# A change to a kernel

A Trainium2 kernel in raw Bass. Each change is traced through the code before it is run; then its result is given, and at the end why.

## The inputs

From the reference program:

~~~python
kernel_name = 'mk_decoder_postln_d2_seqx_r8_329c3f'
~~~

The reference program's inputs, by name, type and shape:

~~~text
x: float32 [32, 128, 128]
ctx_1024: float32 [32, 120, 128]
mask_1x1xSxS2_fk1: float32 [1, 1, 128, 120]
mask_Bx1xSxS2_ff0: float32 [32, 1, 128, 120]
L0_attn_Wq: float32 [128, 128]
L0_attn_Wk: float32 [128, 128]
L0_attn_Wv: float32 [128, 128]
L0_attn_Wc: float32 [128, 128]
L0_attn_terrace_mix: float32 [64]
L0_attn_index_decays: float32 [16, 64]
L0_attn_mega_decays: float32 [16]
L0_xattn_Wq: float32 [128, 128]
L0_xattn_bq: float32 [128]
L0_xattn_Wk: float32 [128, 128]
L0_xattn_bk: float32 [128]
L0_xattn_Wv: float32 [128, 128]
L0_xattn_bv: float32 [128]
L0_xattn_Wo: float32 [128, 128]
L0_xattn_bo: float32 [128]
L0_ffn_router_w: float32 [128, 8]
L0_ffn_w1: float32 [8, 128, 352]
L0_ffn_v1: float32 [8, 128, 352]
L0_ffn_w2: float32 [8, 352, 128]
L0_ffn_bias: float32 [128]
L1_attn_w_qkv: float32 [384, 128]
L1_attn_w_conv1: float32 [128]
L1_xattn_wq: float32 [128, 16, 8]
L1_xattn_wk: float32 [128, 16, 8]
L1_xattn_wv: float32 [128, 16, 8]
L1_xattn_wo: float32 [16, 8, 128]
L1_ffn_weight: float8_e4m3fn [128, 128]
L1_ffn_weight_scale: float32 []
L1_ffn_bias: float32 [128]
~~~

## The kernel

This version passes the check below. Parts that the changes do not touch are left out, as marked.

~~~python
from contextlib import ExitStack
import numpy as np
import concourse.bass as bass
from concourse import mybir
ALU = mybir.AluOpType
ACT = mybir.ActivationFunctionType
AX = mybir.AxisListType
F32 = mybir.dt.float32
F16 = mybir.dt.float16
I32 = mybir.dt.int32
U8 = mybir.dt.uint8
NSEQ, S, D, S2 = 32, 128, 128, 120
H, DH, SEG = 16, 8, 64
NB = 4
NG = NSEQ // NB
NJ, NQ = 4, 4
TERM = 32
NE, FF = 8, 352
CH = [(e, q, min(128, FF - 128 * q)) for e in range(NE) for q in range(3)]
POSITIONS = [("A", 0), ("A", 1), ("A", 2), ("A", 3), ("E", 0), ("E", 1), ("B", 0), ("E", 2), ("B", 1), ("E", 3),
             ("B", 2), ("B", 3)]
STEPS = len(POSITIONS)
E_LATE = 2
LAST = NG + E_LATE
TAIL = 5
CHUNKS_AT = {}
for _c, _at in enumerate([(5, p) for p in (1, 2, 3)] +
                         [(s, p) for s in range(6, 12) for p in ((0, 1, 2, 3) if s % 2 == 0 else (1, 2, 3))]):
    CHUNKS_AT[_at] = _c
assert len(CHUNKS_AT) == len(CH)
AGENT_PE = {(0, 2): (1,), (0, 3): (2,), (1, 0): (3,), (1, 1): (4,), (1, 3): (5,), (2, 0): (6,), (2, 1): (7,),
            (2, 2): (8,), (3, 0): (9, 10, 11)}
AGENT_DVE = {(0, 3): (2,), (1, 0): (3,), (1, 1): (4,), (1, 2): ("softmax c",), (1, 3): (5,), (2, 0): (6,),
             (2, 1): (7,), (2, 2): (8,), (2, 3): ("softmax n",), (3, 0): (9, 10, 11)}
NEG = -1000000000.0
EPS = 1e-5
DEEP = 6
PBUF = 4
WQ, WK, WV, WO = range(4)
def reach(eng, sem, value):
    if isinstance(value, int) and value <= 0:
        return
    eng.wait_ge(sem, value)
# ... lines 44 to 47 left out
    before = 2 * NB * min(i, NG) + NB * max(0, i - E_LATE)
    return ab, e, before, before % STEPS
def slot_at(i, p):
    if p < 0:
        return slot_at(i - 1, p + STEPS) if not isinstance(i, int) or i > 0 else None
    ab, e, before, mod = turn_of(i)
    here = {"A": ab, "B": ab, "E": e}
    st, b = POSITIONS[p]
    if not here[st]:
        return None
    rank = sum(here[s] for s, _ in POSITIONS[:p])
    return st, b, (i - E_LATE if st == "E" else i), before + rank, (mod + rank) % STEPS
def others_of(i):
    if not isinstance(i, int):
        return i - 1, i - 2, i - 3
    return [i - late if 0 <= i - late < NG else None for late in (1, 2, 3)]
def program(eng, step):
    for i in range(3):
        for p in range(STEPS):
            step(i, p)
    with eng.Fori(3, NG) as i:
        for p in range(STEPS):
            step(i, p)
    for i in range(NG, LAST + 1):
        for p in range(STEPS if i < LAST else TAIL):
            step(i, p)
def decoder(nc, x_d, ctx_d, mask0_d, mask1_d, w_d, bias_d, terrace_d, decay_d, mega_d, rw_d, w1_d, v1_d,
            w2_d, conv_d, w8_d, wscale_d, ident_d, causal_d, block_d, lower_d, out_d):
    with ExitStack() as ctx:
        def sb(name, shape, dt=F32):
            return ctx.enter_context(nc.sbuf_tensor(name, shape, dt))
        def ps(name):
            return ctx.enter_context(nc.psum_tensor(name, [128, 512], F32))
        def sem(name):
            return ctx.enter_context(nc.semaphore(name))
# ... lines 83 to 86 left out
        pA, pB, pY = ps("pA"), ps("pB"), ps("pY")
# ... lines 88 to 94 left out
        bias = sb("bias", [128, 6, 128])
# ... lines 96 to 116 left out
        xc = sb("xc", [128, NB, 128])
        xd = sb("xd", [128, NB, 128])
        xe = sb("xe", [128, NB, 128])
# ... lines 120 to 131 left out
        P = sb("P", [128, PBUF, NJ, NQ, 128])
# ... lines 133 to 159 left out
        G = sb("G", [128, 2, 512])
        Hh = sb("Hh", [128, 2, 512])
        yw = sb("yw", [128, 2, NB, 128])
        acc = sb("acc", [128, NB, 128])
        facc = sb("facc", [128, NB, 128])
# ... lines 165 to 169 left out
        dcol = sb("dcol", [128, 8, NB])
# ... lines 171 to 173 left out
        fsc = sb("fsc", [128, 4, NB])
# ... lines 175 to 197 left out
        s_gst, s_gmv, s_gve, s_grs, s_gln = ({s: sem(f"s_{n}{s}") for s in "CDF"}
                                             for n in ("gst", "gmv", "gve", "grs", "gln"))
        s_dpe, s_ddve, s_dact = sem("s_dpe"), sem("s_ddve"), sem("s_dact")
        s_fpe, s_fdve, s_fact = sem("s_fpe"), sem("s_fdve"), sem("s_fact")
        block = ctx.enter_context(nc.Block())
        def mw(st):
            return S if st == "A" else S2
        wbase = {"A": 0, "B": 4, "E": 8}
        x_of = {"A": x0, "B": xa, "E": xd}
        dst_of = {"A": xa, "B": xb, "E": xe}
        RTD = 12
        DPE, DDVE, DACT = 11, 22, 4
        FDVE = 14
        @block.sync
        def _(sp):
            def load_x(n):
                reach(sp, s_ln["A"], NB * n)
                sp.dma_start(x0[:], x_d[bass.ds(n * NB, NB)].rearrange("b t d -> t b d")).then_inc(s_x, 16)
            def load_ctxB(n):
                reach(sp, s_ln["B"], NB * n)
                sp.dma_start(ctxB[0:S2], ctx_d[bass.ds(n * NB, NB)].rearrange("b t d -> t b d")).then_inc(s_ctxB, 16)
            def load_E(n):
                reach(sp, s_ln["E"], NB * n)
                sp.dma_start(ctxE[0:S2], ctx_d[bass.ds(n * NB, NB)].rearrange("b t d -> t b d")).then_inc(s_ctxE, 16)
                sp.dma_start(mask1[:], mask1_d[bass.ds(n * NB, NB)].rearrange("b o t m -> t (b o) m")).then_inc(s_mask1, 16)
            def store(n):
                sp.wait_ge(s_gln["F"], NB * n + NB)
                sp.dma_start(out_d[bass.ds(n * NB, NB)].rearrange("b t d -> t b d"), yout[:]).then_inc(s_out, 16)
            reach(sp, s_setup_pool, 1)
            sp.dma_start(w[:], w_d.rearrange("m p c -> p m c")).then_inc(s_w, 16)
            for dst, src in (
                (ident[:], ident_d), (causal[:], causal_d), (block_diag[:], block_d), (lower[:], lower_d),
                (bias[:].rearrange("p m c -> p (m c)"), bias_d.partition_broadcast(128)),
                (mask0[:], mask0_d[0, 0]), (mix[0:SEG, 0:1], terrace_d), (mix[SEG:128, 0:1], terrace_d),
                (decay[:], decay_d), (mega[:], mega_d.partition_broadcast(SEG)), (rw[:], rw_d), (conv[:], conv_d),
                (w8raw[:], w8_d), (wscale[:], wscale_d.partition_broadcast(128)),
                (wtmp[:, 0], w1_d.rearrange("e d f -> d e f")), (wtmp[:, 1], v1_d.rearrange("e d f -> d e f")),
                (w2[:, :, 0, :], w2_d[:, 0:128, :].rearrange("e p d -> p e d")),
                (w2[:, :, 1, :], w2_d[:, 128:256, :].rearrange("e p d -> p e d")),
                (w2[0:96, :, 2, :], w2_d[:, 256:352, :].rearrange("e p d -> p e d")),
            ):
                sp.dma_start(dst, src).then_inc(s_const, 16)
            load_x(0)
            for i in range(3):
                if i == E_LATE:
                    load_E(0)
                load_ctxB(i)
                load_x(i + 1)
            with sp.Fori(3, NG - 1) as i:
                load_E(i - E_LATE)
                store(i - 3)
                load_ctxB(i)
                load_x(i + 1)
            load_E(NG - 3)
            store(NG - 4)
            load_ctxB(NG - 1)
            for i in range(NG, LAST + 1):
                if i < LAST:
                    load_E(i - E_LATE)
                store(i - 3)
            sp.wait_ge(s_out, 16 * NG)
        n_const = 16 * 19
        @block.tensor
        def _(pe):
# ... lines 262 to 266 left out
            m16 = pM[:].bitcast(F16)
            def front_xT(slot):
                st, b, n, k, u = slot
                if st == "A":
                    pe.wait_ge(s_x, (n + 1) * 16)
                elif st == "B":
                    pe.wait_ge(s_ln["A"], n * NB + (b + 1))
                    pe.wait_ge(s_ctxB, (n + 1) * 16)
                else:
                    pe.wait_ge(s_gln["D"], n * NB + (b + 1))
                    pe.wait_ge(s_ctxE, (n + 1) * 16)
                reach(pe, s_splitT_ev, k)
                last = pe.transpose(pM[:, 0:128], x_of[st][:, b, :], ident[:])
                if st != "A":
                    last = pe.transpose(pM[:, 128:256], (ctxB if st == "B" else ctxE)[:, b, :], ident[:])
                last.then_inc(s_xT, 1)
            def front_proj(slot):
                st, b, n, k, u = slot
                pe.wait_ge(s_xT_ev, k + 1)
                base = wbase[st]
                wr = w[:].rearrange("p m c -> p (m c)")
                if st == "A":
                    pe.matmul(pM[:, 0:384], xcT[:, 0, :], wr[:, 0:384], start=True, stop=True)
                    last = pe.matmul(pM[:, 384:448], w[:, base + WQ, :], xcT[:, 0, SEG:128], start=True, stop=True)
                else:
                    pe.matmul(pM[:, 0:128], xcT[:, 0, :], w[:, base + WQ, :], start=True, stop=True)
                    last = pe.matmul(pM[:, 128:384], xcT[:, 1, :], wr[:, (base + WK) * 128:(base + WO) * 128],
                                     start=True, stop=True)
                last.then_inc(s_proj, 1)
            def scores_split(slot):
                st, b, n, k, u = slot
                pe.wait_ge(s_split, k + 1)
                pe.wait_ge(s_proj_ev, 2 * k + 2)
                if st == "A":
                    pe.wait_ge(s_qT_ev, n * NB + (b + 1))
                for r in range(2):
                    for g in range(NQ):
                        c = (r * NQ + g) * 128
                        last = pe.transpose(m16[:, c:c + 128],
                                            split[:, u % 2, r, NQ * g:NQ * g + NQ].rearrange("p j t d -> p (j t d)"),
                                            ident16[:])
                last.then_inc(s_splitT, 1)
            def scores(slot, j):
                st, b, n, k, u = slot
                if j == 0:
                    pe.wait_ge(s_splitT_ev, k + 1)
                reach(pe, s_max, 4 * k + (j - 1))
                r0 = TERM * j
                for g in range(NQ):
                    last = pe.matmul(pS[j % 2][:, 128 * g:128 * g + mw(st)], splitT[r0:r0 + 24, u % 2, 0, g, :],
                                     splitT[r0:r0 + 24, u % 2, 1, g, 0:mw(st)], start=True, stop=True)
                last.then_inc(s_score, 1)
            def probs_T(slot, j):
                st, b, n, k, u = slot
                pe.wait_ge(s_exp, 4 * k + (j + 1))
                reach(pe, s_PTl, 4 * k + j)
                for g in range(NQ):
                    last = pe.transpose(pT[0:mw(st), 128 * g:128 * g + 128], P[:, u % PBUF, j, g, 0:mw(st)], ident[:])
                last.then_inc(s_PT, 1)
            def values(slot):
# ... lines 327 to 336 left out
                last.then_inc(s_pv, 1)
            def back_pcs(slot):
                st, b, n, k, u = slot
                if st != "A":
                    return
                pe.wait_ge(s_rll, n * NB + (b + 1))
                pe.wait_ge(s_pcl, n * NB + (b + 1))
                pe.wait_ge(s_yo, k + 1)
                for h in range(H):
                    x = NQ * (h % NJ) + h // NJ
                    hi, lo = (t[:, b % 2, x:x + 2, :].rearrange("p x c -> p (x c)") for t in (pch, pcl))
                    pe.matmul(pO[:, h:h + 1], hi, carry_h[:, h:h + 1], start=True, stop=False)
                    pe.matmul(pO[:, h:h + 1], hi, carry_l[:, h:h + 1], start=False, stop=False)
                    last = pe.matmul(pO[:, h:h + 1], lo, carry_h[:, h:h + 1], start=False, stop=True)
                last.then_inc(s_pcs, 1)
            def back_kv(slot):
                st, b, n, k, u = slot
                if st != "A":
                    return
                pe.wait_ge(s_vp, 2 * (n * NB + (b + 1)))
                pe.matmul(pO[:, 0:128], qk32[0:SEG, u % DEEP, 1, :], vp[:], start=True, stop=True)
                pe.matmul(pO[SEG:128, 128:128 + H], ones[0:SEG, 0:SEG], pcs[:], start=True, stop=True).then_inc(s_kv, 1)
            def back_lin(slot):
                st, b, n, k, u = slot
                if st != "A":
                    return
                pe.wait_ge(s_kvm, 2 * (n * NB + (b + 1)))
                pe.matmul(pO[SEG:128, 0:128], qT32[:, u % DEEP, :], kvm[:], start=True, stop=True).then_inc(s_lin, 1)
            def back_yT(slot):
                st, b, n, k, u = slot
                pe.wait_ge(s_yo, k + 1)
                if st == "A":
                    pe.wait_ge(s_y, n * NB + (b + 1))
                pe.transpose(pO[:, 0:128], yo[:, u % 2, :], ident[:]).then_inc(s_yT, 1)
            def back_out(slot):
                st, b, n, k, u = slot
                pe.wait_ge(s_yT_ev, k + 1)
                pe.matmul(pO[:, 0:128], yT[:], w[:, wbase[st] + WO, :], start=True, stop=True).then_inc(s_proj_out, 1)
            def ffn_xT(n):
                pe.wait_ge(s_ln["B"], NB * (n + 1))
                for b in range(NB):
                    last = pe.transpose(pA[:, 128 * b:128 * b + 128], xb[:, b, :], ident[:])
                last.then_inc(s_gT, 1)
# ... lines 380 to 397 left out
            def ffn_chunk(n, c):
                e, q, m = CH[c]
                for bank, hi, lo, done, free in ((pA, w1h, w1l, s_gate, s_gelu), (pB, v1h, v1l, s_val, s_h)):
                    if c == 0:
                        pe.wait_ge(s_gT_ev, 2 * n + 2)
                        pe.wait_ge(s_gTl, n + 1)
                        if bank is pB:
                            reach(pe, s_fdve, FDVE * (n - 2) + 9)
                    else:
                        pe.wait_ge(free, n * len(CH) + c)
                    fs = slice(128 * q, 128 * q + m)
                    pe.matmul(bank[0:m, :], hi[:, e, fs], gTh[:], start=True, stop=False)
                    pe.matmul(bank[0:m, :], hi[:, e, fs], gTl[:], start=False, stop=False)
                    pe.matmul(bank[0:m, :], lo[:, e, fs], gTh[:], start=False, stop=True).then_inc(done, 1)
                if c >= 1:
                    ffn_out(n, c - 1)
            def agent(n, part):
                def each(out, lhs, rhs):
                    for b in range(NB):
                        last = pe.matmul(out(b), lhs(b), rhs(b), start=True, stop=True)
                    last.then_inc(s_dpe, 1)
                needs = {2: None, 3: 1, 4: 3, 5: 6, 6: 7, 7: 8, 8: 9, 9: 12, 10: 13, 11: 14}
                col = lambda b: pY[:, b:b + 1]
                if part == 1:
                    pe.wait_ge(s_gln["C"], NB * (n + 1))
                    for b in range(NB):
                        last = pe.transpose(pA[:, 128 * b:128 * b + 128], xc[:, b, :], ident[:])
                    last.then_inc(s_dpe, 1)
                    return
                if part == 2:
                    pe.wait_ge(s_dact, DACT * n + 1)
                else:
                    pe.wait_ge(s_ddve, DDVE * n + needs[part])
                if part == 2:
                    each(col, lambda b: dT[:, b, :], lambda b: u_col[:])
                elif part == 3:
                    each(col, lambda b: xc[:, b, :], lambda b: dcol[:, 0, b:b + 1])
                elif part == 4:
                    pe.matmul(pY[0:NB, 0:128], dcol[:, 1, :], w[:, 13, :], start=True, stop=True).then_inc(s_dpe, 1)
                elif part == 5:
                    pe.matmul(pY[:, 0:NB], drow[:, 1, :], ident[0:NB, 0:NB], start=True, stop=True).then_inc(s_dpe, 1)
                elif part == 6:
                    pe.matmul(pY[:, 0:NB], w[:, 14, :], dcol[:, 2, :], start=True, stop=True).then_inc(s_dpe, 1)
                elif part == 7:
                    each(col, lambda b: dT[:, b, :], lambda b: dcol[:, 3, b:b + 1])
                elif part == 8:
                    pe.transpose(pY[0:NB, 0:128], dcol[:, 4, :], ident[:]).then_inc(s_dpe, 1)
                elif part == 9:
                    pe.matmul(pY[:, 0:NB], drow[:, 3, :], ident[0:NB, 0:NB], start=True, stop=True).then_inc(s_dpe, 1)
                elif part == 10:
                    each(col, lambda b: xc[:, b, :], lambda b: dcol[:, 5, b:b + 1])
                elif part == 11:
                    each(lambda b: pB[:, 128 * b:128 * b + 128],
                         lambda b: dcol[:, 6, b:b + 1].to_broadcast([128, 128]), lambda b: w[:, 15, :])
            def fp8_xT(n):
                pe.wait_ge(s_fdve, FDVE * n + 8)
                for b in range(NB):
                    last = pe.transpose(pA[:, 128 * b:128 * b + 128], fq[:, 2, b, :], ident[:])
                last.then_inc(s_fpe, 1)
            def fp8_product(n, after_agent):
                pe.wait_ge(s_fact, n + 1)
                if after_agent:
                    pe.wait_ge(s_ddve, DDVE * (n + 1) + 18)
                for b in range(NB):
                    last = pe.matmul(pB[:, 128 * b:128 * b + 128], f16T[:, b, :], w8[:], start=True, stop=True)
                last.then_inc(s_fpe, 1)
            def between(i, p, place):
                nC, nD, nF = others_of(i)
                at = (p, place)
                if nD is not None:
                    if at == (0, 0):
                        ffn_out(nD, len(CH) - 1)
                    if at in AGENT_PE:
                        for part in AGENT_PE[at]:
                            agent(nD, part)
                if nF is not None:
                    if at == (3, 2):
                        fp8_xT(nF)
                    if at == (3, 3):
                        fp8_product(nF, nD is not None)
                if nC is not None:
                    if at == (4, 3):
                        ffn_xT(nC)
                    if at == (5, 0):
                        ffn_router(nC)
                    if at in CHUNKS_AT:
                        ffn_chunk(nC, CHUNKS_AT[at])
            def step(i, p):
                f, g, v, b = (slot_at(i, p - lag) for lag in (0, 1, 3, 4))
                if b: values(b)
                if g: scores_split(g)
                if v: probs_T(v, 0)
                between(i, p, 0)
                if b: back_pcs(b)
                if f: front_xT(f)
                if g:
                    scores(g, 0)
                    scores(g, 1)
                if v: probs_T(v, 1)
                if b: back_kv(b)
                between(i, p, 1)
                if f: front_proj(f)
                if b: back_lin(b)
                if v: probs_T(v, 2)
                if g: scores(g, 2)
                if b: back_yT(b)
                between(i, p, 2)
                if g: scores(g, 3)
                if v: probs_T(v, 3)
                if b: back_out(b)
                between(i, p, 3)
            program(pe, step)
        @block.scalar
        def _(act):
# ... lines 512 to 515 left out
            act.activation(ident16[:], ident[:], ACT.Copy).then_inc(s_setup_act, 1)
            def front_xT(slot):
                st, b, n, k, u = slot
                act.wait_ge(s_xT, k + 1)
                reach(act, s_proj, k)
                width = 1 if st == "A" else 2
                act.activation(xcT[:, 0:width, :], pM[:, 0:128 * width].rearrange("p (a c) -> p a c", a=width),
                               ACT.Copy).then_inc(s_xT_ev, 1)
            def front_proj(slot):
                st, b, n, k, u = slot
                if st == "B":
                    return
                act.wait_ge(s_proj, k + 1)
                reach(act, s_proj_out, k - DEEP + 1)
                act.activation(qk32[:, u % DEEP].rearrange("p a c -> p (a c)"), pM[:, 0:256], ACT.Copy)\
                    .then_inc(s_proj_ev, 1)
                act.activation(v32[:, u % DEEP, :], pM[:, 256:384], ACT.Copy).then_inc(s_proj_ev, 1)
                if st == "A":
                    act.activation(qT32[:, u % DEEP, :], pM[:, 384:448], ACT.Copy).then_inc(s_qT_ev, 1)
            def scores_split(slot):
                st, b, n, k, u = slot
                act.wait_ge(s_splitT, k + 1)
                reach(act, s_score, 4 * k - 4)
                act.activation(splitT[:, u % 2].rearrange("p r g c -> p (r g c)"), m16, ACT.Copy)\
                    .then_inc(s_splitT_ev, 1)
            def exp(slot):
                st, b, n, k, u = slot
                for j in range(NJ):
                    act.wait_ge(s_shift, 4 * k + (j + 1))
                    t = P[:, u % PBUF, j, :, 0:mw(st)]
                    act.activation(t, t, ACT.Exp).then_inc(s_exp, 1)
            def probs_hi(slot, j):
                st, b, n, k, u = slot
                act.wait_ge(s_PT, 4 * k + (j + 1))
                if j == 0:
                    reach(act, s_pv, k)
                act.activation(PTh[0:mw(st), j, :, :], pT[0:mw(st), :].rearrange("p (g l) -> p g l", g=NQ), ACT.Copy)\
                    .then_inc(s_PTh, 1)
            def carry_hi(slot):
                st, b, n, k, u = slot
                if st != "A":
                    return
                act.wait_ge(s_exp, 4 * k + 4)
                reach(act, s_pcs, n * NB + (b - 1))
                act.activation(pch[:, b % 2, 0:H, :], P[0:SEG, u % PBUF, :, :, 0:SEG].rearrange("p j g c -> p (j g) c"),
                               ACT.Copy).then_inc(s_pch, 1)
            def back_yT(slot):
                st, b, n, k, u = slot
                act.wait_ge(s_yT, k + 1)
                act.activation(yT[:], pO[:, 0:128], ACT.Copy).then_inc(s_yT_ev, 1)
            def ffn_xT(n):
                act.wait_ge(s_gT, n + 1)
                act.activation(gT32[:].rearrange("p b c -> p (b c)"), pA[:], ACT.Copy).then_inc(s_gT_ev, 1)
                act.activation(gTh[:], pA[:], ACT.Copy).then_inc(s_gT_ev, 1)
# ... lines 570 to 572 left out
            def ffn_chunk(n, c):
                e, q, m = CH[c]
                act.wait_ge(s_gate, n * len(CH) + (c + 1))
                if c >= 2:
                    act.wait_ge(s_h, n * len(CH) + (c - 1))
                act.activation(G[0:m, c % 2, :], pA[0:m, :], ACT.Gelu).then_inc(s_gelu, 1)
            def agent_xT(n):
                act.wait_ge(s_dpe, DPE * n + 1)
                act.activation(dT[:].rearrange("p b c -> p (b c)"), pA[:], ACT.Copy).then_inc(s_dact, 1)
            def agent_token(n):
                act.wait_ge(s_ddve, DDVE * n + 2)
                act.activation(dcol[:, 7, :], dcol[:, 7, :], ACT.Exp).then_inc(s_dact, 1)
            def agent_exp(n, dve_step, row, stat):
                act.wait_ge(s_ddve, DDVE * n + dve_step)
                act.activation(drow[:, row, :], pY[0:NB, 0:128], ACT.Exp, bias=dstat[:, stat:stat + 1],
                               accum_out=dstat[:, stat + 1:stat + 2]).then_inc(s_dact, 1)
            def fp8_xT(n):
                act.wait_ge(s_fpe, 2 * n + 1)
                act.activation(f16T[:].rearrange("p b c -> p (b c)"), pA[:], ACT.Copy).then_inc(s_fact, 1)
            def between(i, p, place):
                nC, nD, nF = others_of(i)
                at = (p, place)
                if nD is not None:
                    for part in AGENT_PE.get(at, ()):
                        if part == 1: agent_xT(nD)
                        if part == 2: agent_token(nD)
                        if part == 4: agent_exp(nD, 4, 0, 0)
                        if part == 8: agent_exp(nD, 10, 2, 2)
                if nF is not None and at == (3, 2):
                    fp8_xT(nF)
                if nC is not None:
                    if at == (4, 3):
                        ffn_xT(nC)
                    if at == (5, 0):
                        ffn_router(nC)
                    if at in CHUNKS_AT:
                        ffn_chunk(nC, CHUNKS_AT[at])
            def step(i, p):
                f, g, m, v, b = (slot_at(i, p - lag) for lag in (0, 1, 2, 3, 4))
                if g: scores_split(g)
                if v: probs_hi(v, 0)
                between(i, p, 0)
                if f: front_xT(f)
                if v: probs_hi(v, 1)
                between(i, p, 1)
                if f: front_proj(f)
                if m: exp(m)
                if v: probs_hi(v, 2)
                if b: back_yT(b)
                between(i, p, 2)
                if v: probs_hi(v, 3)
                between(i, p, 3)
                if v: carry_hi(v)
            m16 = pM[:].bitcast(F16)
            program(act, step)
        @block.gpsimd
        def _(pool):
            for t in (ctxB, ctxE, split, vl, pch, pcl):
                pool.memset(t[:], 0.0)
# ... lines 632 to 640 left out
            def carry_pool(c):
                pool.tensor_tensor(idle_pool[:, c:c + 1], half[:, 0:1], half[:, 0:1], ALU.add)
            def halves(out, in_):
                return pool.tensor_scalar(out, in_, 1.0, 1.0, ALU.mult, ALU.mult)
# ... lines 645 to 662 left out
            def shift(slot, j):
                st, b, n, k, u = slot
                pool.wait_ge(s_max, 4 * k + (j + 1))
                t = P[:, u % PBUF, j, :, 0:mw(st)]
                pool.tensor_tensor(t, t, smax[:, u % PBUF, j, :].unsqueeze(2).to_broadcast([128, NQ, mw(st)]),
                                   ALU.subtract).then_inc(s_shift, 1)
            def carry_lo(slot):
                st, b, n, k, u = slot
                if st != "A":
                    return
                pool.wait_ge(s_pch, n * NB + (b + 1))
                pool.tensor_tensor(pcl[:, b % 2, 0:H, :],
                                   P[0:SEG, u % PBUF, :, :, 0:SEG].rearrange("p j g c -> p (j g) c"),
                                   pch[:, b % 2, 0:H, :], ALU.subtract).then_inc(s_pcl, 1)
            def back_rstd(slot):
                st, b, n, k, u = slot
                pool.wait_ge(s_ve, k + 1)
                pool.tensor_tensor(rstd[:, u % 2:u % 2 + 1], ve[:, u % 2:u % 2 + 1], half[:, 0:1], ALU.pow)\
                    .then_inc(s_rstd, 1)
            def group_rstd(s, n):
                pool.wait_ge(s_gve[s], n + 1)
                pool.tensor_tensor(grs[s][:], gve[s][:], half[:], ALU.pow).then_inc(s_grs[s], 1)
# ... lines 685 to 691 left out
            def ffn_add(n, e):
                pool.wait_ge(s_acc, (NE + 1) * n + (e + 1))
                pool.wait_ge(s_yw, NE * n + (e + 1))
                pool.tensor_tensor(acc[:], acc[:], yw[:, e % 2], ALU.add).then_inc(s_acc, 1)
            def between(i, p, place):
                nC, nD, nF = others_of(i)
                at = (p, place)
                if nD is not None:
                    if at == (0, 0):
                        ffn_add(nD, NE - 1)
                        group_rstd("C", nD)
                    if at == (3, 1):
                        group_rstd("D", nD)
                if nF is not None and at == (3, 3):
                    group_rstd("F", nF)
                if nC is not None:
                    if at == (4, 3):
                        ffn_start(nC)
                    c = CHUNKS_AT.get(at, 0)
                    if c > 0 and c % 3 == 0:
                        ffn_add(nC, c // 3 - 1)
            def step(i, p):
                f, g, v, b = (slot_at(i, p - lag) for lag in (0, 1, 3, 4))
                between(i, p, 0)
                if g:
                    shift(g, 0)
                    shift(g, 1)
                between(i, p, 1)
                if f: front_split(f)
                between(i, p, 2)
                if g:
                    shift(g, 2)
                    shift(g, 3)
                between(i, p, 3)
                if b: back_rstd(b)
                if v: carry_lo(v)
            program(pool, step)
        @block.vector
        def _(dve):
            def carry_dve(c):
                dve.memset(idle[:, c:c + 1], 0.0)
            done_setup = [0]
            def step(ins):
                done_setup[0] += 1
                ins.then_inc(s_setup_dve, 1)
                dve.wait_ge(s_setup_dve, done_setup[0])
# ... lines 738 to 764 left out
            def front_proj(slot):
                st, b, n, k, u = slot
                if st != "B":
                    return
                dve.wait_ge(s_proj, k + 1)
                reach(dve, s_proj_out, k - DEEP + 1)
                dve.tensor_tensor(qk32[:, u % DEEP].rearrange("p a c -> p (a c)"), pM[:, 0:256],
                                  bias[:, 0:2, :].rearrange("p a c -> p (a c)"), ALU.add).then_inc(s_proj_ev, 1)
                dve.tensor_tensor(v32[:, u % DEEP, :], pM[:, 256:384], bias[:, 2, :], ALU.add).then_inc(s_proj_ev, 1)
            def scores(slot, j):
                st, b, n, k, u = slot
                m = mw(st)
                dve.wait_ge(s_score, 4 * k + (j + 1))
                if j == 0:
                    reach(dve, s_proj_out, k - PBUF + 1)
                if st == "E" and j == 0:
                    dve.wait_ge(s_mask1, (n + 1) * 16)
                carry_dve(j % 2)
                mask = {"A": causal[:], "B": mask0[:], "E": mask1[:, b, :]}[st]
                for g in range(NQ):
                    last = dve.tensor_tensor_reduce(P[:, u % PBUF, j, g, 0:m], pS[j % 2][:, 128 * g:128 * g + m], mask,
                                                    1.0, -3e38, ALU.add, ALU.max, smax[:, u % PBUF, j, g:g + 1])
                last.then_inc(s_max, 1)
            def probs_lo(slot, j):
                st, b, n, k, u = slot
                dve.wait_ge(s_PTh, 4 * k + (j + 1))
                if j == 0:
                    reach(dve, s_pv, k)
                dve.tensor_tensor(PTl[0:mw(st), j, :, :], pT[0:mw(st), :].rearrange("p (g l) -> p g l", g=NQ),
                                  PTh[0:mw(st), j, :, :], ALU.subtract).then_inc(s_PTl, 1)
            def oview():
                return pO[:, 0:H * (DH + 1)].rearrange("p (h d) -> p h d", h=H)
            def back_y(slot):
# ... lines 798 to 812 left out
                if st == "A":
                    dve.wait_ge(s_rlh, na)
                    dve.tensor_tensor(carry_l[:], carry_w[:], carry_h[:], ALU.subtract).then_inc(s_rll, 1)
            def back_vp(slot):
                st, b, n, k, u = slot
                if st != "A":
                    return
                dve.wait_ge(s_pcs, n * NB + (b + 1))
                dve.tensor_tensor(vp[:].rearrange("p (h d) -> p h d", h=H),
                                  v32[0:SEG, u % DEEP, :].rearrange("p (h d) -> p h d", h=H),
                                  pO[0:SEG, 0:H].unsqueeze(2).to_broadcast([SEG, H, DH]), ALU.mult).then_inc(s_vp, 1)
                dve.tensor_copy(pcs[:], pO[0:SEG, 0:H]).then_inc(s_vp, 1)
            def back_kvm(slot):
                st, b, n, k, u = slot
                if st != "A":
                    return
                dve.wait_ge(s_kv, n * NB + (b + 1))
                dve.tensor_scalar(rsum[SEG:128, :], pO[SEG:128, 128:128 + H], EPS, None, ALU.add)\
                    .then_inc(s_kvm, 1)
                dve.tensor_tensor(kvm[:], pO[:, 0:128], block_diag[:], ALU.mult).then_inc(s_kvm, 1)
# ... lines 833 to 851 left out
            def back_res(slot):
                st, b, n, k, u = slot
                i = u % 2
                dve.wait_ge(s_proj_out, k + 1)
                dve.tensor_tensor(res[:, i, :], pO[:, 0:128], x_of[st][:, b, :], ALU.add).then_inc(s_res, 1)
                dve.wait_ge(s_res, k + 1)
                if st == "B":
                    dve.tensor_tensor(res[:, i, :], res[:, i, :], bias[:, 3, :], ALU.add).then_inc(s_resb, 1)
                    dve.wait_ge(s_resb, n * NB + (b + 1))
                dve.bn_stats(st6[:, i, :], res[:, i, :]).then_inc(s_st, 1)
# ... lines 862 to 864 left out
                dve.wait_ge(s_mv, k + 1)
                dve.tensor_scalar(ve[:, i:i + 1], mv[:, i, 1:2], EPS, None, ALU.add).then_inc(s_ve, 1)
            def last_norm(slot):
                st, b, n, k, u = slot
                i = u % 2
                dve.wait_ge(s_rstd, k + 1)
                if st == "B":
                    reach(dve, s_acc, (NE + 1) * (n - 1) + 1)
                    reach(dve, s_gT, n)
                dve.tensor_scalar(dst_of[st][:, b, :], res[:, i, :], mv[:, i, 0:1], rstd[:, i:i + 1],
                                  ALU.subtract, ALU.mult).then_inc(s_ln[st], 1)
            def group_stats(s, n, src):
                for b in range(NB):
                    dve.bn_stats(gst[s][:, b, :], src[:, b, :]).then_inc(s_gst[s], 1)
                dve.wait_ge(s_gst[s], NB * n + NB)
                carry_dve(3)
                for b in range(NB):
                    dve.bn_aggr(gmv[s][:, b, :], gst[s][:, b, :]).then_inc(s_gmv[s], 1)
                dve.wait_ge(s_gmv[s], NB * n + NB)
                dve.tensor_scalar(gve[s][:], gmv[s][:, :, 1], EPS, None, ALU.add).then_inc(s_gve[s], 1)
            def group_norm(s, n, src, dst):
                dve.wait_ge(s_grs[s], n + 1)
                for b in range(NB):
                    dve.tensor_scalar(dst[:, b, :], src[:, b, :], gmv[s][:, b, 0:1], grs[s][:, b:b + 1],
                                      ALU.subtract, ALU.mult).then_inc(s_gln[s], 1)
# ... lines 890 to 899 left out
                def over(t, a):
                    return t.unsqueeze(a).to_broadcast([128, NB, NE, NE])
# ... lines 902 to 924 left out
            def ffn_chunk(n, c):
                e, q, m = CH[c]
                dve.wait_ge(s_gelu, n * len(CH) + (c + 1))
                dve.wait_ge(s_val, n * len(CH) + (c + 1))
                if c >= 2:
                    dve.wait_ge(s_y2, n * len(CH) + (c - 1))
                dve.tensor_tensor(Hh[0:m, c % 2, :], pB[0:m, :], G[0:m, c % 2, :], ALU.mult).then_inc(s_h, 1)
                if q == 0 and e >= 1:
                    ffn_weigh(n, e - 1)
            def agent(n, part):
                def step(number, ins):
                    ins.then_inc(s_ddve, 1)
                    dve.wait_ge(s_ddve, DDVE * n + number)
                def product(i):
                    dve.wait_ge(s_dpe, DPE * n + i)
                def exped(i):
                    dve.wait_ge(s_dact, DACT * n + i)
                if part == 2:
                    product(2)
                    step(1, dve.tensor_scalar(dcol[:, 0, :], pY[:, 0:NB], float(D) ** -0.5, None, ALU.mult))
                    step(2, dve.tensor_tensor(dcol[:, 7, :], dcol[:, 0, :], dcol[:, 0, :], ALU.subtract))
                elif part == 3:
                    product(3)
                    step(3, dve.tensor_copy(dcol[:, 1, :], pY[:, 0:NB]))
                elif part == 4:
                    product(4)
                    step(4, dve.tensor_reduce(dstat[:, 0:1], pY[0:NB, 0:128], AX.X, ALU.max, negate=True))
                elif part == "softmax c":
                    exped(3)
                    step(5, dve.reciprocal(dstat[:, 1:2], dstat[:, 1:2]))
                    step(6, dve.tensor_scalar(drow[:, 1, :], drow[:, 0, :], dstat[:, 1:2], None, ALU.mult))
                elif part in (5, 6, 7):
                    product(part)
                    step(part + 2, dve.tensor_copy(dcol[:, part - 3, :], pY[:, 0:NB]))
                elif part == 8:
                    product(8)
                    step(10, dve.tensor_reduce(dstat[:, 2:3], pY[0:NB, 0:128], AX.X, ALU.max, negate=True))
                elif part == "softmax n":
                    exped(4)
                    step(11, dve.reciprocal(dstat[:, 3:4], dstat[:, 3:4]))
                    step(12, dve.tensor_scalar(drow[:, 3, :], drow[:, 2, :], dstat[:, 3:4], None, ALU.mult))
                elif part in (9, 10):
                    product(part)
                    step(part + 4, dve.tensor_copy(dcol[:, part - 4, :], pY[:, 0:NB]))
                elif part == 11:
                    product(11)
                    for b in range(NB):
                        step(15 + b, dve.tensor_scalar(acc[:, b, :], pB[:, 128 * b:128 * b + 128], dcol[:, 7, b:b + 1],
                                                       None, ALU.mult))
                    for b in range(NB):
                        step(19 + b, dve.tensor_tensor(acc[:, b, :], acc[:, b, :], xc[:, b, :], ALU.add))
                    group_stats("D", n, acc)
            def fp8_step(n, number, ins):
                ins.then_inc(s_fdve, 1)
                dve.wait_ge(s_fdve, FDVE * n + number)
            def fp8_quantise(n):
                dve.wait_ge(s_ln["E"], NB * (n + 1))
                fp8_step(n, 1, dve.tensor_reduce(fsc[:, 0, :], xe[:], AX.X, ALU.max, apply_absolute_value=True))
                fp8_step(n, 2, dve.tensor_scalar(fsc[:, 1, :], fsc[:, 0, :], 1e-12, 1.0 / 448.0, ALU.max, ALU.mult))
                dve.tensor_scalar(fsc[:, 3, :], fsc[:, 1, :], wscale[:, 0:1], None, ALU.mult)
                fp8_step(n, 3, dve.reciprocal(fsc[:, 2, :], fsc[:, 1, :]))
                fp8_step(n, 4, dve.tensor_tensor(fq[:, 0], xe[:], fsc[:, 2, :].unsqueeze(2).to_broadcast([128, NB, 128]),
                                                 ALU.mult))
                fp8_step(n, 5, dve.tensor_scalar(fq[:, 1].bitcast(I32), fq[:, 0].bitcast(I32), 0x7F800000, None,
                                                 ALU.bitwise_and))
                fp8_step(n, 6, dve.tensor_scalar(fq[:, 1], fq[:, 1], 2.0 ** -6, 1.5 * 2.0 ** 20, ALU.max, ALU.mult))
                fp8_step(n, 7, dve.tensor_tensor(fq[:, 0], fq[:, 0], fq[:, 1], ALU.add))
                fp8_step(n, 8, dve.tensor_tensor(fq[:, 2], fq[:, 0], fq[:, 1], ALU.subtract))
            def fp8_finish(n):
                dve.wait_ge(s_fpe, 2 * n + 2)
                fp8_step(n, 9, dve.tensor_tensor(facc[:], pB[:].rearrange("p (b c) -> p b c", b=NB),
                                                 fsc[:, 3, :].unsqueeze(2).to_broadcast([128, NB, 128]), ALU.mult))
                fp8_step(n, 10, dve.tensor_tensor(facc[:], facc[:],
                                                  bias[:, 5, :].unsqueeze(1).to_broadcast([128, NB, 128]), ALU.add))
                for b in range(NB):
                    fp8_step(n, 11 + b, dve.tensor_tensor(facc[:, b, :], facc[:, b, :], xe[:, b, :], ALU.add))
                group_stats("F", n, facc)
            def between(i, p, place):
                nC, nD, nF = others_of(i)
                at = (p, place)
                if nD is not None:
                    if at == (0, 0):
                        ffn_weigh(nD, NE - 1)
                        dve.wait_ge(s_acc, (NE + 1) * (nD + 1))
                        group_stats("C", nD, acc)
                    if at == (0, 1):
                        group_norm("C", nD, acc, xc)
                    for part in AGENT_DVE.get(at, ()):
                        agent(nD, part)
                    if at == (3, 2):
                        group_norm("D", nD, acc, xd)
                if nF is not None:
                    if at == (3, 1):
                        fp8_quantise(nF)
                    if at == (3, 3):
                        fp8_finish(nF)
                    if at == (4, 0):
                        reach(dve, s_out, 16 * nF)
                        group_norm("F", nF, facc, yout)
                if nC is not None:
                    if at == (5, 0):
                        router_logits(nC)
                    if at == (5, 1):
                        router_gates(nC)
                    if at in CHUNKS_AT:
                        ffn_chunk(nC, CHUNKS_AT[at])
            def step(i, p):
                f, g, v, b, c = (slot_at(i, p - lag) for lag in (0, 1, 3, 4, 5))
                if c: last_norm(c)
                if b: back_y(b)
                if v: probs_lo(v, 0)
                between(i, p, 0)
                if b: back_vp(b)
                if g:
                    scores(g, 0)
                    scores(g, 1)
                if v: probs_lo(v, 1)
                if b: back_kvm(b)
                between(i, p, 1)
                if f: front_proj(f)
                if b: back_ylin(b)
                if v: probs_lo(v, 2)
                if g: scores(g, 2)
                between(i, p, 2)
                if g: scores(g, 3)
                if v: probs_lo(v, 3)
                if b: back_res(b)
                between(i, p, 3)
            dve.wait_ge(s_setup_pool, 5)
            program(dve, step)
def kernel(**inputs):
# ... lines 1056 to 1064 left out
    arrays = {
# ... lines 1066 to 1077 left out
        "lower": np.tile(np.concatenate([np.tril(np.ones((NE, NE)), -1).ravel(), NE - 1.0 - np.arange(NE)]), (128, 1))
# ... lines 1079 to 1082 left out
    for name, t in arrays.items():
        t = np.ascontiguousarray(t)
        feeds[f"in_{name}"] = t
        args.append(nc.dram_tensor(f"in_{name}", t.shape, mybir.dt.from_np(t.dtype), kind="ExternalInput").ap())
    args.append(nc.dram_tensor("out_0", (NSEQ, S, D), F32, kind="ExternalOutput").ap())
# ... lines 1088 to 1091 left out
~~~

## The check

Each version is built for the chip and then run in the instruction-level simulator with its race detector on. The run must end, and the outputs must be finite and agree with the reference within bounds. A version can fail by a data race, a semaphore race, a deadlock, NaN or inf, wrong values, a read of memory that it has not written, or a refusal by the build. The simulator fills memory that was never written with NaN and refuses most reads of bytes that still belong to an earlier tile. The race detector takes semaphore waits and drains, with what follows from them, as order. Queue order serves between TensorE's matmuls and transposes, except in the row-tile case below; on another engine it does not order a compute instruction's write after an earlier compute instruction's read, whatever the distance. It also counts as data races, when nothing orders them, two engines on one PSUM bank and 32-partition quadrant, reads included; two matmuls from different row tiles of one tiling mode into one bank and quadrant; and two Pool instructions in which different Q7 cores both read or both write the same 16 partitions, the cores being counted from each operand's start partition. A wait on an engine's compute instruction covers its earlier compute instructions. Most reads of SBUF or PSUM bytes last written under another tensor's name are refused, padding included.

## Change 1, to the kernel above

~~~diff
--- before.py
+++ after.py
@@ -29,9 +29,9 @@
     CHUNKS_AT[_at] = _c
 assert len(CHUNKS_AT) == len(CH)
 AGENT_PE = {(0, 2): (1,), (0, 3): (2,), (1, 0): (3,), (1, 1): (4,), (1, 3): (5,), (2, 0): (6,), (2, 1): (7,),
-            (2, 2): (8,), (3, 0): (9, 10, 11)}
+            (2, 2): (8,), (3, 0): (9,), (3, 1): (10,), (3, 2): (11,)}
 AGENT_DVE = {(0, 3): (2,), (1, 0): (3,), (1, 1): (4,), (1, 2): ("softmax c",), (1, 3): (5,), (2, 0): (6,),
-             (2, 1): (7,), (2, 2): (8,), (2, 3): ("softmax n",), (3, 0): (9, 10, 11)}
+             (2, 1): (7,), (2, 2): (8,), (2, 3): ("softmax n",), (3, 0): (9,), (3, 1): (10,), (3, 2): (11,)}
 NEG = -1000000000.0
 EPS = 1e-5
 DEEP = 6
@@ -206,8 +206,8 @@
         x_of = {"A": x0, "B": xa, "E": xd}
         dst_of = {"A": xa, "B": xb, "E": xe}
         RTD = 12
-        DPE, DDVE, DACT = 11, 22, 4
-        FDVE = 14
+        DPE, DDVE, DACT = 11, 18, 4
+        FDVE = 13
         @block.sync
         def _(sp):
             def load_x(n):
@@ -402,7 +402,7 @@
                         pe.wait_ge(s_gT_ev, 2 * n + 2)
                         pe.wait_ge(s_gTl, n + 1)
                         if bank is pB:
-                            reach(pe, s_fdve, FDVE * (n - 2) + 9)
+                            reach(pe, s_ddve, DDVE * n)
                     else:
                         pe.wait_ge(free, n * len(CH) + c)
                     fs = slice(128 * q, 128 * q + m)
@@ -424,6 +424,8 @@
                         last = pe.transpose(pA[:, 128 * b:128 * b + 128], xc[:, b, :], ident[:])
                     last.then_inc(s_dpe, 1)
                     return
+                if part == 11:
+                    reach(pe, s_fdve, FDVE * (n - 1) + 12)
                 if part == 2:
                     pe.wait_ge(s_dact, DACT * n + 1)
                 else:
@@ -454,10 +456,8 @@
                 for b in range(NB):
                     last = pe.transpose(pA[:, 128 * b:128 * b + 128], fq[:, 2, b, :], ident[:])
                 last.then_inc(s_fpe, 1)
-            def fp8_product(n, after_agent):
+            def fp8_product(n):
                 pe.wait_ge(s_fact, n + 1)
-                if after_agent:
-                    pe.wait_ge(s_ddve, DDVE * (n + 1) + 18)
                 for b in range(NB):
                     last = pe.matmul(pB[:, 128 * b:128 * b + 128], f16T[:, b, :], w8[:], start=True, stop=True)
                 last.then_inc(s_fpe, 1)
@@ -471,10 +471,10 @@
                         for part in AGENT_PE[at]:
                             agent(nD, part)
                 if nF is not None:
-                    if at == (3, 2):
+                    if at == (2, 2):
                         fp8_xT(nF)
-                    if at == (3, 3):
-                        fp8_product(nF, nD is not None)
+                    if at == (2, 3):
+                        fp8_product(nF)
                 if nC is not None:
                     if at == (4, 3):
                         ffn_xT(nC)
@@ -484,24 +484,24 @@
                         ffn_chunk(nC, CHUNKS_AT[at])
             def step(i, p):
                 f, g, v, b = (slot_at(i, p - lag) for lag in (0, 1, 3, 4))
+                if g: scores_split(g)
                 if b: values(b)
-                if g: scores_split(g)
                 if v: probs_T(v, 0)
+                if f: front_xT(f)
                 between(i, p, 0)
-                if b: back_pcs(b)
-                if f: front_xT(f)
                 if g:
                     scores(g, 0)
                     scores(g, 1)
+                if b: back_pcs(b)
                 if v: probs_T(v, 1)
+                between(i, p, 1)
                 if b: back_kv(b)
-                between(i, p, 1)
                 if f: front_proj(f)
+                if v: probs_T(v, 2)
                 if b: back_lin(b)
-                if v: probs_T(v, 2)
                 if g: scores(g, 2)
+                between(i, p, 2)
                 if b: back_yT(b)
-                between(i, p, 2)
                 if g: scores(g, 3)
                 if v: probs_T(v, 3)
                 if b: back_out(b)
@@ -598,7 +598,7 @@
                         if part == 2: agent_token(nD)
                         if part == 4: agent_exp(nD, 4, 0, 0)
                         if part == 8: agent_exp(nD, 10, 2, 2)
-                if nF is not None and at == (3, 2):
+                if nF is not None and at == (2, 2):
                     fp8_xT(nF)
                 if nC is not None:
                     if at == (4, 3):
@@ -611,18 +611,18 @@
                 f, g, m, v, b = (slot_at(i, p - lag) for lag in (0, 1, 2, 3, 4))
                 if g: scores_split(g)
                 if v: probs_hi(v, 0)
+                if f: front_xT(f)
                 between(i, p, 0)
-                if f: front_xT(f)
                 if v: probs_hi(v, 1)
                 between(i, p, 1)
                 if f: front_proj(f)
-                if m: exp(m)
                 if v: probs_hi(v, 2)
+                if v: carry_hi(v)
+                between(i, p, 2)
                 if b: back_yT(b)
-                between(i, p, 2)
                 if v: probs_hi(v, 3)
                 between(i, p, 3)
-                if v: carry_hi(v)
+                if m: exp(m)
             m16 = pM[:].bitcast(F16)
             program(act, step)
         @block.gpsimd
@@ -700,9 +700,9 @@
                     if at == (0, 0):
                         ffn_add(nD, NE - 1)
                         group_rstd("C", nD)
-                    if at == (3, 1):
+                    if at == (3, 3):
                         group_rstd("D", nD)
-                if nF is not None and at == (3, 3):
+                if nF is not None and at == (3, 1):
                     group_rstd("F", nF)
                 if nC is not None:
                     if at == (4, 3):
@@ -722,9 +722,9 @@
                 if g:
                     shift(g, 2)
                     shift(g, 3)
+                if v: carry_lo(v)
+                if b: back_rstd(b)
                 between(i, p, 3)
-                if b: back_rstd(b)
-                if v: carry_lo(v)
             program(pool, step)
         @block.vector
         def _(dve):
@@ -969,15 +969,15 @@
                 elif part == 11:
                     product(11)
                     for b in range(NB):
-                        step(15 + b, dve.tensor_scalar(acc[:, b, :], pB[:, 128 * b:128 * b + 128], dcol[:, 7, b:b + 1],
-                                                       None, ALU.mult))
-                    for b in range(NB):
-                        step(19 + b, dve.tensor_tensor(acc[:, b, :], acc[:, b, :], xc[:, b, :], ALU.add))
+                        dve.scalar_tensor_tensor(out=acc[:, b, :], in0=pB[:, 128 * b:128 * b + 128],
+                                                 scalar=dcol[:, 7, b:b + 1], in1=xc[:, b, :], op0=ALU.mult,
+                                                 op1=ALU.add).then_inc(s_ddve, 1)
+                    dve.wait_ge(s_ddve, DDVE * (n + 1))
                     group_stats("D", n, acc)
             def fp8_step(n, number, ins):
                 ins.then_inc(s_fdve, 1)
                 dve.wait_ge(s_fdve, FDVE * n + number)
-            def fp8_quantise(n):
+            def fp8_scale(n):
                 dve.wait_ge(s_ln["E"], NB * (n + 1))
                 fp8_step(n, 1, dve.tensor_reduce(fsc[:, 0, :], xe[:], AX.X, ALU.max, apply_absolute_value=True))
                 fp8_step(n, 2, dve.tensor_scalar(fsc[:, 1, :], fsc[:, 0, :], 1e-12, 1.0 / 448.0, ALU.max, ALU.mult))
@@ -985,6 +985,7 @@
                 fp8_step(n, 3, dve.reciprocal(fsc[:, 2, :], fsc[:, 1, :]))
                 fp8_step(n, 4, dve.tensor_tensor(fq[:, 0], xe[:], fsc[:, 2, :].unsqueeze(2).to_broadcast([128, NB, 128]),
                                                  ALU.mult))
+            def fp8_round(n):
                 fp8_step(n, 5, dve.tensor_scalar(fq[:, 1].bitcast(I32), fq[:, 0].bitcast(I32), 0x7F800000, None,
                                                  ALU.bitwise_and))
                 fp8_step(n, 6, dve.tensor_scalar(fq[:, 1], fq[:, 1], 2.0 ** -6, 1.5 * 2.0 ** 20, ALU.max, ALU.mult))
@@ -992,12 +993,12 @@
                 fp8_step(n, 8, dve.tensor_tensor(fq[:, 2], fq[:, 0], fq[:, 1], ALU.subtract))
             def fp8_finish(n):
                 dve.wait_ge(s_fpe, 2 * n + 2)
-                fp8_step(n, 9, dve.tensor_tensor(facc[:], pB[:].rearrange("p (b c) -> p b c", b=NB),
-                                                 fsc[:, 3, :].unsqueeze(2).to_broadcast([128, NB, 128]), ALU.mult))
-                fp8_step(n, 10, dve.tensor_tensor(facc[:], facc[:],
-                                                  bias[:, 5, :].unsqueeze(1).to_broadcast([128, NB, 128]), ALU.add))
                 for b in range(NB):
-                    fp8_step(n, 11 + b, dve.tensor_tensor(facc[:, b, :], facc[:, b, :], xe[:, b, :], ALU.add))
+                    dve.scalar_tensor_tensor(out=facc[:, b, :], in0=pB[:, 128 * b:128 * b + 128],
+                                             scalar=fsc[:, 3, b:b + 1], in1=bias[:, 5, :], op0=ALU.mult,
+                                             op1=ALU.add).then_inc(s_fdve, 1)
+                dve.wait_ge(s_fdve, FDVE * n + 12)
+                fp8_step(n, 13, dve.tensor_tensor(facc[:], facc[:], xe[:], ALU.add))
                 group_stats("F", n, facc)
             def between(i, p, place):
                 nC, nD, nF = others_of(i)
@@ -1011,14 +1012,16 @@
                         group_norm("C", nD, acc, xc)
                     for part in AGENT_DVE.get(at, ()):
                         agent(nD, part)
-                    if at == (3, 2):
+                    if at == (3, 3):
                         group_norm("D", nD, acc, xd)
                 if nF is not None:
+                    if at == (2, 0):
+                        fp8_scale(nF)
+                    if at == (2, 1):
+                        fp8_round(nF)
+                    if at == (3, 0):
+                        fp8_finish(nF)
                     if at == (3, 1):
-                        fp8_quantise(nF)
-                    if at == (3, 3):
-                        fp8_finish(nF)
-                    if at == (4, 0):
                         reach(dve, s_out, 16 * nF)
                         group_norm("F", nF, facc, yout)
                 if nC is not None:
@@ -1030,20 +1033,20 @@
                         ffn_chunk(nC, CHUNKS_AT[at])
             def step(i, p):
                 f, g, v, b, c = (slot_at(i, p - lag) for lag in (0, 1, 3, 4, 5))
-                if c: last_norm(c)
                 if b: back_y(b)
                 if v: probs_lo(v, 0)
                 between(i, p, 0)
-                if b: back_vp(b)
                 if g:
                     scores(g, 0)
                     scores(g, 1)
+                if b: back_vp(b)
                 if v: probs_lo(v, 1)
+                if c: last_norm(c)
+                between(i, p, 1)
                 if b: back_kvm(b)
-                between(i, p, 1)
                 if f: front_proj(f)
+                if v: probs_lo(v, 2)
                 if b: back_ylin(b)
-                if v: probs_lo(v, 2)
                 if g: scores(g, 2)
                 between(i, p, 2)
                 if g: scores(g, 3)
~~~

### Trace

1. Hunks in order.
- AGENT_PE/AGENT_DVE: parts 9, 10, 11 move to (3,0), (3,1), (3,2).
- DDVE 22 to 18, FDVE 14 to 13.
- PE ffn_chunk c=0 on pB: the wait becomes s_ddve >= 18n.
- Agent part 11: new wait s_fdve >= 13(n-1)+12 before writing pB.
- fp8_product loses after_agent; fp8_xT and fp8_product move to (2,2), (2,3) on PE; ACT fp8_xT moves to (2,2).
- PE, ACT, Pool and DVE steps are reordered (pM, pO, pT, pS, P users).
- Pool: group_rstd D at (3,3), F at (3,1).
- DVE: part 11 and fp8_finish use scalar_tensor_tensor; quantise is split over (2,0), (2,1); finish at (3,0); norm F at (3,1); norm D at (3,3).

2. Counters. Part 11 adds 4 to 14, so 18 = DDVE. fp8: 8 + 4 + 1 = 13 = FDVE. `needs` for part 11 is 14, still step(14) from part 10. s_dpe: 11 parts, one each. The increments agree.

3. Indices of others_of: nC=i-1, nD=i-2, nF=i-3. At i=5: C=4, D=3, F=2. pB users in one i: chunk 23 of nD ended in the previous turn's (11,3); fp8_product(nF) at (2,3); part 11(nD) at (3,2); chunks of nC from (5,1).

4. Does fp8_product(nF) write pB while DVE still reads chunk 23 of nD? The removed wait was s_ddve of agent n+1. PE ran ffn_out(nD, 23) at (0,0); its body is left out, but agent part 1 at (0,2) waits s_gln["C"] >= 4(nD+1), whose group norm follows acc, which follows chunk 23's Hh on DVE. A wait on a DVE instruction covers its earlier ones, so pB is free by (0,2). With nD None (i=10), nF=7: the last pB reader is agent part 11(7) at i=9, and front_xT for E later waits s_gln["D"]; E of n=7 begins in turn 9 or 10. E slots at turn i carry n=i-2, so at i=9 E(7) is fronted at p=4, after (3,3): s_gln["D"] waited. Closed, for i=3 also (F=0, D=1).

5. pB part 11(nD) against fp8_finish(nF): s_fdve >= 13(nD-1)+12 = 13nF+12, the fourth read of pB. At nD=0: -1, skipped; right. DVE order: finish at (3,0), part 11 at (3,2). Product at PE (2,3) precedes. Closed. PE chunk 0 of nC at (5,1): s_ddve >= 18·nC = 18(nD+1), part 11's reads all done. nC=0: skipped. But nC=2, i=3: D=1 fine. Does it also cover finish of nF? DVE order puts finish earlier. Closed.

6. pA. fp8_xT(nF) at (2,2) writes pA; previous user part 1's transposes(nD), read by ACT agent_xT; part 2 waits s_dact, so free. If nD is None (i=10): last pA use was chunk 23 gelu of n=7 in turn 8, then agent(7) in turn 9; waited. Next pA writer ffn_xT(nC) at (4,3): waits s_ln["B"] only; ACT read of pA by fp8_xT(nF): fp8_product waited s_fact nF+1 at (2,3) on PE. Closed.

7. pY. The parts still chain through s_ddve; part 10 needs 13, part 11 needs 14. ffn_out uses of pY for nC begin later, after part 11's wait. Closed for printed lines. Part 9 reads drow[:,3], step 12 at (2,3). ACT agent_exp 8 at (2,2) precedes ACT fp8_xT(nF) at (2,2) in both orders of nD then nF: PE part 8 then fp8_xT. DVE step 10 at (2,2), no dependence on fp8. Closed.

8. fp8_scale(nF) at DVE (2,0): waits s_ln["E"] >= 4(nF+1). E(nF) is in turn nF+2=i-1, with E b=3 at position 9. last_norm lags 5: position 9+5=14, which is p=2 of turn i. Now last_norm(c) is called after scores and probs_lo 1, before between(i,p,1). So at p=2, last_norm of E3 runs after between(i,2,0). fp8_scale at (2,0) comes before it in DVE program order.

9. Is rank 9 truly E b=3? POSITIONS: 0 A0, 1 A1, 2 A2, 3 A3, 4 E0, 5 E1, 6 B0, 7 E2, 8 B1, 9 E3, 10 B2, 11 B3. Yes. `slot_at(i, p - 5)` at p=2 gives slot_at(i,-3), i.e. slot_at(i-1, 9): E3 with n=i-1-2=i-3=nF. So its last_norm is at step (i,2).

10. Does any other instruction bump s_ln["E"]? last_norm increments s_ln[st] once per slot, four per n; nothing else printed does. In turn i=3: nF=0, fp8_scale(0) waits s_ln["E"] >= 4. Increments so far: E0 (position 4, last_norm at position 9), E1 (5 to 10), E2 (7 to p=0 of turn 3), giving 3. E3 comes at (3, p=2) after between(3,2,0). The wait sits on the DVE queue in front of the instruction that would meet it.11. Can DVE pass a wait? The Trainium skill gives VectorE a strict FIFO queue, and `dve.wait_ge(s_ln["E"], NB * (n + 1))` stands in DVE's own stream, so later instructions do not run past it. The fourth increment is stuck behind a wait for it. In the earlier order `if c: last_norm(c)` opened the step and the quantise stood at (3,1), so the wait was met. Moving last_norm behind place 0 and the scale to (2,0) crosses them. Finding: DVE stops at turn 3, p=2.

12. Does an earlier stall or race come first? Other moved last_norm users: group_stats C at (0,0) does not read dst_of. back_res reads x_of["B"]=xa, ordered by its own slots. PE front_xT for B waits `s_ln["A"], n*NB+(b+1)`: B0 at p=6 needs A0, last_norm at p=5, fine; B1 at p=8 needs A1 at p=6; B2 at p=10 needs A2 at p=7. ffn_xT(nC) at (4,3) needs B3: position 11+5=16, p=4, before place 3. Closed.

13. Reordered PE step: scores_split before values, both on different banks (pM; values is left out). It waits s_split from Pool, one position back. front_xT before between 0 writes pM after scores_split's readout, `reach(pe, s_splitT_ev, k)`; ACT's scores_split comes first in its step. back_pcs after scores needs s_pcl, which Pool carry_lo gave a step earlier, and s_yo from DVE back_y, first in its step. ACT exp at the end of a step serves probs_T one step later. No cycle in these.

14. The new operands: scalar_tensor_tensor has one PSUM tensor (pB), a [128,1] fp32 scalar in SBUF and one SBUF tensor, which the PSUM rule permits; all start at partition 0. `facc` add uses facc and xe after the wait at 12. Legal.

15. Forecast: turns 0 to 2 have no nF, so they run by the printed lines; at i=3, p=2, place 0, DVE waits for s_ln["E"] = 4 with 3 reached, and the only increment follows it on the same queue. This holds on every schedule: a hang. No certain race or build refusal is met earlier in the printed lines.

Verdict before the run: it deadlocks (chance of passing: 3 in 100).

### Result

The version deadlocked.

~~~text
DeadlockException: Deadlock detected!
simulate(): machine quiescent with 16 timeline(s) still parked — deadlock:
  Core 0: DVE waits for an instruction of its own.
  The program has branches, so an instruction said to be still to come may never run.
  Core 0: DVE is stuck at I-14444 (TensorReduce, kernel.py:982): s_lnE (Sem156) is 3 and must be >= 4. DVE I-14256 (TensorScalarPtr, kernel.py:874) adds 1 on each pass of its loop, and DVE is stuck in that loop at I-14444; 13 more instructions would add to it.
  Core 0: ACT is stuck at I-9727 (Activation, kernel.py:552): s_PT (Sem126) is 110 and must be >= 111. PE I-4603 (Matmult, kernel.py:324) adds 1 on each pass of its loo
~~~

## Trying a fix

Steps 8 to 11 found this: DVE's TensorReduce in `fp8_scale` needs `s_lnE` at 4, finds 3, and the missing increment is E3's `last_norm`, later in the same stream. The scale must follow `last_norm`; place 1 of p=2 does. The ACT line, at `s_PT` 110, is cut.

~~~diff
--- before.py
+++ after.py
@@ -1016,5 +1016,5 @@
                         group_norm("D", nD, acc, xd)
                 if nF is not None:
-                    if at == (2, 0):
+                    if at == (2, 1):
                         fp8_scale(nF)
                     if at == (2, 1):
~~~

At (2, 1) `last_norm` of E3 has already been issued; its `s_rstd` comes from Pool's previous step. `fp8_scale` still stands before `fp8_round`, and PE's `fp8_xT` at (2, 2) still finds step 8 coming. No count changes. In the last turn p=2 lies inside `TAIL`. The remaining risk is a second fault among the reordered steps, where left-out lines such as `back_y` and `values` take part, which the early stop may have hidden. Chance of passing: 84 in 100.

The patched version passed the check.

The run confirms that placing `fp8_scale(nF)` at `(2, 1)` ends the wait on DVE's own later increment; no chip ran it. This cures the fault: `last_norm` of E3 now precedes the scale, and no wait is added. It gives up only the spread of `fp8_scale` and `fp8_round` over two places. The rest of the change is kept, and the pass covers its hunks together, none of them alone.

## Why change 1 failed

The rule is that a wait which an engine meets before the instruction that satisfies it, in its own stream, never ends. It comes from VectorE's strict FIFO queue, which step 11 takes from the Trainium skill. Before the change `if c: last_norm(c)` opened the step and the quantise stood at `(3, 1)`, well after it. A chip would hang too (not run).

The trace in hindsight. The forecast was right and the cause is the real one. Steps 8 to 10 decided it, with step 11 adding that DVE cannot pass the wait. One clause is false: step 6 gives agent(7) as the last use of pA before turn 10, but `fp8_xT(6)` at (2, 2) of turn 9 comes after it; `fp8_product(6)` waits for its readout by `s_fact`, so the step's conclusion stands.

Step 7's "ffn_out uses of pY for nC begin later" and step 13's "both on different banks" rest partly on left-out lines. The patched version ran to the end with the pB and pA hand-overs of steps 4 to 6 and the new operands of step 14 unchanged. That agrees with those steps, though it tests none of them alone.

To carry over. When a wait, or the instruction that meets it, moves within one engine's schedule, recount the lagged position of the last increment and compare its place within the step with the wait's place.
